# Attention layer, pass that finds the largest edge score: ordering of the Vector engine's reductions across tile trips

A Trainium2 kernel in raw Bass, reviewed for correctness before it was run.

## The reference

~~~python
import numpy as np
import jax
import jax.numpy as jnp
def _softmax(x, axis=-1):
    return jax.nn.softmax(x, axis=axis)
def _gelu(x):
    return jax.nn.gelu(x, approximate=True)
def _silu(x):
    return jax.nn.silu(x)
def _sigmoid(x):
    return jax.nn.sigmoid(x)
def _layernorm(x, axis=-1, eps=1e-05):
    m = jnp.mean(x, axis=axis, keepdims=True)
    v = jnp.var(x, axis=axis, keepdims=True)
    return (x - m) / jnp.sqrt(v + eps)
def _scatter_add(tgt, idx, src, axis=0):
    return tgt.at[idx].add(src)
def _segment_sum(src, seg, n):
    return jax.ops.segment_sum(src, seg, n)
kernel_name = 'mk_gnn_resnorm_d4_gnn_r32_00016c'
def setup_inputs(seed: int=0):
    np.random.seed(seed)
    _w = jnp.asarray
    def _rec_inputs():
        import jax
        import jax.numpy as jnp
        _gk = jax.random.key(seed)
        x = -0.0003713 + 1 * jax.random.normal(jax.random.fold_in(_gk, 1), (3125, 128), jnp.float32)
        src = jax.random.randint(jax.random.fold_in(_gk, 2), (100000,), 0, 3125, jnp.int32)
        dst = jnp.minimum((3125 * jax.random.uniform(jax.random.fold_in(_gk, 3), (100000,)) ** 2.0).astype(jnp.int32), 99999)
        _o = jnp.argsort(dst, stable=True)
        src = src[_o]
        dst = dst[_o]
        edge_weight = jax.random.uniform(jax.random.fold_in(_gk, 13), (100000,), jnp.float32, 0.0, 1)
        return (x, src, dst, edge_weight)
    x, src, dst, edge_weight = _rec_inputs()
    def _L0_gnn_setup():
        import jax, jax.numpy as jnp
        import numpy as np
        N_NODES = 3125
        HOP = 3
        def _spmm(edge_row, edge_col, edge_vals, emb):
            msgs = edge_vals[:, None] * emb[edge_col]
            return jax.ops.segment_sum(msgs, edge_row, num_segments=N_NODES)
        key = jax.random.key(seed)
        k1, k2, k3, k4 = jax.random.split(key, 4)
        n_edges = 100000
        users_emb = jax.random.normal(k1, (N_NODES, 128), dtype=jnp.float32)
        edge_row = jax.random.randint(k2, (n_edges,), 0, N_NODES, dtype=jnp.int64)
        edge_col = jax.random.randint(k3, (n_edges,), 0, N_NODES, dtype=jnp.int64)
        edge_vals = jax.random.uniform(k4, (n_edges,), dtype=jnp.float32)
        return {'users_emb': users_emb, 'edge_row': edge_row, 'edge_col': edge_col, 'edge_vals': edge_vals}
    _L0_gnn_all = _L0_gnn_setup()
    _L0_gnn_in = {k: v for k, v in _L0_gnn_all.items() if k in ()}
    del _L0_gnn_all
    def _L1_gnn_setup():
        import jax, jax.numpy as jnp
        import numpy as np
        N = 3125
        E = 50000
        IN_D = 128
        OUT_D = 32
        H = 4
        NEG_SLOPE = 0.2
        key = jax.random.key(seed)
        k0, k1, k2, k3, k4 = jax.random.split(key, 5)
        features = jax.random.normal(k0, (N, IN_D), dtype=jnp.float32)
        edge_index = jax.random.randint(k1, (2, E), 0, N, dtype=jnp.int32)
        W = jax.random.normal(k2, (OUT_D, IN_D), dtype=jnp.float32) * 0.05
        b = jnp.zeros((OUT_D,), dtype=jnp.float32)
        att_src = jax.random.normal(k3, (H, OUT_D), dtype=jnp.float32) * 0.05
        att_dst = jax.random.normal(k4, (H, OUT_D), dtype=jnp.float32) * 0.05
        return {'features': features, 'W': W, 'b': b, 'att_src': att_src, 'att_dst': att_dst, 'edge_index': edge_index}
    _L1_gnn_all = _L1_gnn_setup()
    _L1_gnn_in = {k: v for k, v in _L1_gnn_all.items() if k in ('W', 'b', 'att_src', 'att_dst')}
    del _L1_gnn_all
    def _L2_gnn_setup():
        import jax, jax.numpy as jnp
        import numpy as np
        N_NODES = 3125
        IN_DIM = 128
        HID_DIM = 128
        N_EDGES = 25000
        BN_EPS = 1e-05
        key = jax.random.key(seed)
        ks = jax.random.split(key, 8)
        x = jax.random.normal(ks[0], (N_NODES, IN_DIM), dtype=jnp.float32)
        edge_index = jax.random.randint(ks[1], (2, N_EDGES), 0, N_NODES, dtype=jnp.int64)
        s1 = 1.0 / np.sqrt(IN_DIM)
        W1 = jax.random.uniform(ks[2], (IN_DIM, HID_DIM), jnp.float32, -s1, s1)
        b1 = jax.random.uniform(ks[3], (HID_DIM,), jnp.float32, -s1, s1)
        gamma = jnp.ones((HID_DIM,), jnp.float32)
        beta = jnp.zeros((HID_DIM,), jnp.float32)
        s2 = 1.0 / np.sqrt(HID_DIM)
        W2 = jax.random.uniform(ks[4], (HID_DIM, HID_DIM), jnp.float32, -s2, s2)
        b2 = jax.random.uniform(ks[5], (HID_DIM,), jnp.float32, -s2, s2)
        return {'x': x, 'edge_index': edge_index, 'W1': W1, 'b1': b1, 'gamma': gamma, 'beta': beta, 'W2': W2, 'b2': b2}
    _L2_gnn_all = _L2_gnn_setup()
    _L2_gnn_in = {k: v for k, v in _L2_gnn_all.items() if k in ('W1', 'b1', 'gamma', 'beta', 'W2', 'b2')}
    del _L2_gnn_all
    def _L3_gnn_setup():
        import jax, jax.numpy as jnp
        import numpy as np
        N_NODES = 50000
        N_EDGES = 12500
        D = 128
        NUM_LAYERS = 3
        DELTA = 4.0
        BN_EPS = 1e-05
        LN_EPS = 1e-05
        STD_EPS = 1e-30
        N_AGG = 4
        N_SCAL = 3
        def _pna_layer(h, src, dst, Mw, Mb, Uw, Ub, bn_g, bn_b, mix_w, mix_b):
            N = h.shape[0]
            msg = jnp.concatenate([h[src], h[dst]], axis=-1) @ Mw.T + Mb
            deg = jax.ops.segment_sum(jnp.ones((msg.shape[0],), msg.dtype), dst, num_segments=N)
            s1 = jax.ops.segment_sum(msg, dst, num_segments=N)
            s2 = jax.ops.segment_sum(msg * msg, dst, num_segments=N)
            mx = jax.ops.segment_max(msg, dst, num_segments=N)
            mn = jax.ops.segment_min(msg, dst, num_segments=N)
            degc = deg[:, None]
            mean = s1 / degc
            var = jax.nn.relu(s2 / degc - mean * mean)
            std = jnp.sqrt(var + STD_EPS)
            agg = jnp.concatenate([mx, mn, std, var], axis=-1)
            logd = jnp.log(deg + 1.0)[:, None]
            h_neigh = jnp.concatenate([agg, agg * (logd / DELTA), agg * (DELTA / logd)], axis=-1)
            u = jnp.concatenate([h, h_neigh], axis=-1) @ Uw.T + Ub
            u = u * jnp.sqrt(1.0 / N)
            mu = jnp.mean(u, axis=0)
            v = jnp.mean((u - mu) ** 2, axis=0)
            u = (u - mu) / jnp.sqrt(v + BN_EPS) * bn_g + bn_b
            out = jax.nn.leaky_relu(u @ mix_w.T + mix_b, 0.01)
            return out + h
        key = jax.random.key(seed)
        ks = jax.random.split(key, 8)
        L = NUM_LAYERS
        s = 0.05
        feat = jax.random.normal(ks[0], (N_NODES, D), jnp.float32)
        src = jax.random.randint(ks[1], (N_EDGES,), 0, N_NODES, dtype=jnp.int32)
        dst = jax.random.randint(ks[2], (N_EDGES,), 0, N_NODES, dtype=jnp.int32)
        u_in = (N_AGG * N_SCAL + 1) * D
        Mw = jax.random.normal(ks[3], (L, D, 2 * D), jnp.float32) * s
        Mb = jnp.zeros((L, D), jnp.float32)
        Uw = jax.random.normal(ks[4], (L, D, u_in), jnp.float32) * s
        Ub = jnp.zeros((L, D), jnp.float32)
        bn_g = jnp.ones((L, D), jnp.float32)
        bn_b = jnp.zeros((L, D), jnp.float32)
        mix_w = jax.random.normal(ks[5], (L, D, D), jnp.float32) * s
        mix_b = jnp.zeros((L, D), jnp.float32)
        ln_g = jnp.ones((L, D), jnp.float32)
        ln_b = jnp.zeros((L, D), jnp.float32)
        return dict(feat=feat, src=src, dst=dst, Mw=Mw, Mb=Mb, Uw=Uw, Ub=Ub, bn_g=bn_g, bn_b=bn_b, mix_w=mix_w, mix_b=mix_b, ln_g=ln_g, ln_b=ln_b)
    _L3_gnn_all = _L3_gnn_setup()
    _L3_gnn_in = {k: v for k, v in _L3_gnn_all.items() if k in ('Mw', 'Mb', 'Uw', 'Ub', 'bn_g', 'bn_b', 'mix_w', 'mix_b', 'ln_g', 'ln_b')}
    del _L3_gnn_all
    return {'x': x, 'src': src, 'dst': dst, 'edge_weight': edge_weight, 'L1_gnn_W': _L1_gnn_in['W'], 'L1_gnn_b': _L1_gnn_in['b'], 'L1_gnn_att_src': _L1_gnn_in['att_src'], 'L1_gnn_att_dst': _L1_gnn_in['att_dst'], 'L2_gnn_W1': _L2_gnn_in['W1'], 'L2_gnn_b1': _L2_gnn_in['b1'], 'L2_gnn_gamma': _L2_gnn_in['gamma'], 'L2_gnn_beta': _L2_gnn_in['beta'], 'L2_gnn_W2': _L2_gnn_in['W2'], 'L2_gnn_b2': _L2_gnn_in['b2'], 'L3_gnn_Mw': _L3_gnn_in['Mw'], 'L3_gnn_Mb': _L3_gnn_in['Mb'], 'L3_gnn_Uw': _L3_gnn_in['Uw'], 'L3_gnn_Ub': _L3_gnn_in['Ub'], 'L3_gnn_bn_g': _L3_gnn_in['bn_g'], 'L3_gnn_bn_b': _L3_gnn_in['bn_b'], 'L3_gnn_mix_w': _L3_gnn_in['mix_w'], 'L3_gnn_mix_b': _L3_gnn_in['mix_b'], 'L3_gnn_ln_g': _L3_gnn_in['ln_g'], 'L3_gnn_ln_b': _L3_gnn_in['ln_b']}
def reference(x, src, dst, edge_weight, L1_gnn_W, L1_gnn_b, L1_gnn_att_src, L1_gnn_att_dst, L2_gnn_W1, L2_gnn_b1, L2_gnn_gamma, L2_gnn_beta, L2_gnn_W2, L2_gnn_b2, L3_gnn_Mw, L3_gnn_Mb, L3_gnn_Uw, L3_gnn_Ub, L3_gnn_bn_g, L3_gnn_bn_b, L3_gnn_mix_w, L3_gnn_mix_b, L3_gnn_ln_g, L3_gnn_ln_b):
    import jax
    import jax.numpy as jnp
    def _L0_gnn_ref(users_emb, edge_row, edge_col, edge_vals):
        import jax, jax.numpy as jnp
        import numpy as np
        N_NODES = 3125
        HOP = 3
        def _spmm(edge_row, edge_col, edge_vals, emb):
            msgs = edge_vals[:, None] * emb[edge_col]
            return jax.ops.segment_sum(msgs, edge_row, num_segments=N_NODES)
        acc = users_emb
        emb = users_emb
        for _ in range(HOP):
            emb = _spmm(edge_row, edge_col, edge_vals, emb)
            acc = acc + emb
        return acc / jnp.asarray(HOP + 1, dtype=users_emb.dtype)
    def _L1_gnn_ref(features, W, b, att_src, att_dst, edge_index):
        import jax, jax.numpy as jnp
        import numpy as np
        N = 3125
        E = 50000
        IN_D = 128
        OUT_D = 32
        H = 4
        NEG_SLOPE = 0.2
        src = edge_index[0]
        dst = edge_index[1]
        Wh = features @ W.T + b
        a_src = Wh @ att_src.T
        a_dst = Wh @ att_dst.T
        e = a_src[src] + a_dst[dst]
        e = jnp.where(e > 0, e, NEG_SLOPE * e)
        e = e - jnp.max(e)
        exp_e = jnp.exp(e)
        denom = jax.ops.segment_sum(exp_e, src, num_segments=N)
        alpha = exp_e / (denom[src] + 1e-16)
        msg = Wh[src][:, None, :] * alpha[:, :, None]
        out = jax.ops.segment_sum(msg, dst, num_segments=N)
        return out.reshape(N, H * OUT_D)
    def _L2_gnn_ref(x, edge_index, W1, b1, gamma, beta, W2, b2):
        import jax, jax.numpy as jnp
        import numpy as np
        N_NODES = 3125
        IN_DIM = 128
        HID_DIM = 128
        N_EDGES = 25000
        BN_EPS = 1e-05
        src = edge_index[0]
        dst = edge_index[1]
        agg = jax.ops.segment_sum(x[src], dst, num_segments=x.shape[0])
        h = agg + x
        h = h @ W1 + b1
        mean = jnp.mean(h, axis=0)
        var = jnp.var(h, axis=0)
        h = (h - mean) * jax.lax.rsqrt(var + BN_EPS) * gamma + beta
        h = jax.nn.relu(h)
        h = h @ W2 + b2
        return jax.nn.relu(h)
    def _L3_gnn_ref(feat, src, dst, Mw, Mb, Uw, Ub, bn_g, bn_b, mix_w, mix_b, ln_g, ln_b):
        import jax, jax.numpy as jnp
        import numpy as np
        N_NODES = 50000
        N_EDGES = 12500
        D = 128
        NUM_LAYERS = 3
        DELTA = 4.0
        BN_EPS = 1e-05
        LN_EPS = 1e-05
        STD_EPS = 1e-30
        N_AGG = 4
        N_SCAL = 3
        def _pna_layer(h, src, dst, Mw, Mb, Uw, Ub, bn_g, bn_b, mix_w, mix_b):
            N = h.shape[0]
            msg = jnp.concatenate([h[src], h[dst]], axis=-1) @ Mw.T + Mb
            deg = jax.ops.segment_sum(jnp.ones((msg.shape[0],), msg.dtype), dst, num_segments=N)
            s1 = jax.ops.segment_sum(msg, dst, num_segments=N)
            s2 = jax.ops.segment_sum(msg * msg, dst, num_segments=N)
            mx = jax.ops.segment_max(msg, dst, num_segments=N)
            mn = jax.ops.segment_min(msg, dst, num_segments=N)
            degc = deg[:, None]
            mean = s1 / degc
            var = jax.nn.relu(s2 / degc - mean * mean)
            std = jnp.sqrt(var + STD_EPS)
            agg = jnp.concatenate([mx, mn, std, var], axis=-1)
            logd = jnp.log(deg + 1.0)[:, None]
            h_neigh = jnp.concatenate([agg, agg * (logd / DELTA), agg * (DELTA / logd)], axis=-1)
            u = jnp.concatenate([h, h_neigh], axis=-1) @ Uw.T + Ub
            u = u * jnp.sqrt(1.0 / N)
            mu = jnp.mean(u, axis=0)
            v = jnp.mean((u - mu) ** 2, axis=0)
            u = (u - mu) / jnp.sqrt(v + BN_EPS) * bn_g + bn_b
            out = jax.nn.leaky_relu(u @ mix_w.T + mix_b, 0.01)
            return out + h
        N = feat.shape[0]
        loops = jnp.arange(N, dtype=src.dtype)
        src_sl = jnp.concatenate([src, loops])
        dst_sl = jnp.concatenate([dst, loops])
        h = feat
        for l in range(NUM_LAYERS):
            h = _pna_layer(h, src_sl, dst_sl, Mw[l], Mb[l], Uw[l], Ub[l], bn_g[l], bn_b[l], mix_w[l], mix_b[l])
            mu = jnp.mean(h, axis=-1, keepdims=True)
            v = jnp.mean((h - mu) ** 2, axis=-1, keepdims=True)
            h = (h - mu) / jnp.sqrt(v + LN_EPS) * ln_g[l] + ln_b[l]
            h = jax.nn.elu(h)
        return h
    edge_index = jnp.stack([src, dst])
    x = _layernorm(x + _L0_gnn_ref(x, src, dst, edge_weight), axis=-1)
    x = _layernorm(x + _L1_gnn_ref(x, L1_gnn_W, L1_gnn_b, L1_gnn_att_src, L1_gnn_att_dst, edge_index), axis=-1)
    x = _layernorm(x + _L2_gnn_ref(x, edge_index, L2_gnn_W1, L2_gnn_b1, L2_gnn_gamma, L2_gnn_beta, L2_gnn_W2, L2_gnn_b2), axis=-1)
    x = _layernorm(x + _L3_gnn_ref(x, src, dst, L3_gnn_Mw, L3_gnn_Mb, L3_gnn_Uw, L3_gnn_Ub, L3_gnn_bn_g, L3_gnn_bn_b, L3_gnn_mix_w, L3_gnn_mix_b, L3_gnn_ln_g, L3_gnn_ln_b), axis=-1)
    return x
_drawn_inputs = setup_inputs
def setup_inputs(seed=0):
    import zlib
    import numpy as np
    out = dict(_drawn_inputs(seed))
    spreads = {'L1_gnn_b': (0.0, 0.1),
     'L2_gnn_gamma': (1.0, 0.2),
     'L2_gnn_beta': (0.0, 0.1),
     'L3_gnn_Mb': (0.0, 0.537),
     'L3_gnn_Ub': (0.0, 0.8),
     'L3_gnn_bn_g': (1.0, 0.2),
     'L3_gnn_bn_b': (0.0, 0.1),
     'L3_gnn_mix_b': (0.0, 0.1),
     'L3_gnn_ln_g': (1.0, 0.2),
     'L3_gnn_ln_b': (0.0, 0.1)}
    factors = {'L1_gnn_att_src': 5.232, 'L2_gnn_b1': 8.0}
    for name, (base, spread) in spreads.items():
        noise = np.random.default_rng([zlib.crc32(name.encode()), seed]).standard_normal(out[name].shape)
        drawn = base * np.exp(spread * noise) if base else spread * noise
        out[name] = jnp.asarray(drawn.astype(out[name].dtype))
    for name, factor in factors.items():
        out[name] = (out[name] * factor).astype(out[name].dtype)
    return out
~~~

## The kernel before

This version failed with a data race:

~~~text
RaceCondition: Single-core race (core 0)
WRITE(gat_best_junk) without proper synchronization with prior op WRITE(gat_best_junk) which is DVE instruction #4255, but this WRITE is only synchronized with DVE instructions through #4254.
Prior Instruction I-4177 : DVE TENSOR_TENSOR_REDUCE_SUB_MAX out=[dt.bfloat16@gat_best_junk_set:[[12800, 128], [1, 3200]], dt.float32@gat_best_now_set:[[8, 128], [1, 1]]] in=[dt.float32@gat_a_dst_set:[[12800, 128], [1, 3200]], dt.float32@gat_pen_set:[[6400, 128], [1, 3200]], -300000000000000000000000000000000000000, 1] isa_opcode=174 verify=True op_name=TENSOR_TENSOR_REDUCE_SUB_MAX rd1_en=True subdim=0 shape=CustomDveShape.TTSS imm2=0.0 row=1 perf_max=0 stateful=False 
Current Instruction I-4184 : DVE TENSOR_TENSOR_REDUCE_SUB_MAX out=[dt.bfloat16@gat_best_junk_set:[[12800, 128], [1, 3200]], dt.float32@gat_best_now_set+4:[[8, 128], [1, 1]]] in=[dt.float32@gat_a_dst_set:[[12800, 128], [1, 3200]], dt.float32@gat_pen_set+3200:[[6400, 128], [1, 3200]], -300000000000000000000000000000000000000, 1] isa_opcode=174 verify=True op_name=TENSOR_TENSOR_REDUCE_SUB_MAX rd1_en=True subdim=0 shape=CustomDveShape.TTSS imm2=0.0 row=1 perf_max=0 stateful=False 
~~~

Parts that the change does not touch are left out, as marked.

~~~python
import concourse.bass as bass
from concourse import mybir
from contextlib import ExitStack
FP32 = mybir.dt.float32
BF16 = mybir.dt.bfloat16
FP16 = mybir.dt.float16
INT32 = mybir.dt.int32
ALU = mybir.AluOpType
ACT = mybir.ActivationFunctionType
AX = mybir.AxisListType
P = 128
N_NODES = 3125
FEAT = 128
NT = -(-N_NODES // P)
NP = NT * P
N_EDGES = 100000
EI = 512
EP = -(-N_EDGES // EI) * EI
ET = EP // P
WIN = 16
CELLS = WIN * NT
NWIN = NP // WIN
PER = P // WIN
STEPS = N_EDGES // P + NWIN
SG = -(-STEPS // P)
CHUNK = 400
NC = NP // CHUNK
BIG = 1e30
# ... lines 29 to 35 left out
def windows_and_steps(nc, io, st):
    with ExitStack() as ctx:
        def sb(name, shape, dt):
            return ctx.enter_context(nc.sbuf_tensor(name, shape, dt))
        def sem(name):
            return ctx.enter_context(nc.semaphore(name))
# ... lines 42 to 76 left out
        psT = [ctx.enter_context(nc.psum_tensor(f"psT{i}", [P, 512], FP32)) for i in range(2)]
# ... lines 78 to 202 left out
def build_adjacency(nc, st):
    RING = 8
    with ExitStack() as ctx:
        def sb(name, shape, dt):
            return ctx.enter_context(nc.sbuf_tensor(name, shape, dt))
        def sem(name):
            return ctx.enter_context(nc.semaphore(name))
# ... lines 210 to 221 left out
        ps = ctx.enter_context(nc.psum_tensor("ps_windows", [P, 4 * 512], FP32))
        ps_t = [ctx.enter_context(nc.psum_tensor(f"ps_t{i}", [P, 512], FP32)) for i in range(2)]
        SUMS = 2 * 512
# ... lines 225 to 234 left out
        TB = -(-NT // 4)
        AHEAD = 2
# ... lines 237 to 364 left out
def signal(nc, st, name):
    if name not in st["signals"]:
        st["signals"][name] = Signal(st["keep"].enter_context(nc.semaphore(name)))
# ... lines 368 to 497 left out
    return buf[:, :].rearrange("p (t f) -> p t f", f=FEAT)
def norm_rows(nc, st, x):
    sig, stats, moments, scale, shift = st["sig"], st["norm_stats"], st["norm_moments"], st["norm_scale"], st["norm_shift"]
    ready, rooted, scaled = sig["to_act"], sig["from_act"], sig["scaled"]
    with nc.Block() as block:
        @block.vector
        def _(dve):
            link = Steps(dve, sig["dve"])
            for t in range(NT):
                last = dve.bn_stats(out=stats[:, t, :], in_=tile(x, t))
            link(last)
            for t in range(NT):
                last = dve.bn_aggr(out=moments[:, t, :], in_=stats[:, t, :])
            last.then_inc(ready.sem, 1)
            dve.wait_ge(rooted.sem, rooted.at(1))
            link(dve.reciprocal(scale[:, :], scale[:, :]))
            dve.scalar_tensor_tensor(shift[:, :], moments[:, :, 0], -1.0, scale[:, :], ALU.mult, ALU.mult).then_inc(scaled.sem, 1)
            dve.wait_ge(scaled.sem, scaled.at(1))
            for t in range(1, NT, 2):
                last = dve.tensor_scalar(tile(x, t), tile(x, t), scale[:, t:t + 1], shift[:, t:t + 1], ALU.mult, ALU.add)
            link(last)
            link.done()
        @block.scalar
        def _(act):
            act.wait_ge(ready.sem, ready.at(1))
            act.activation(scale[:, :], moments[:, :, 1], ACT.Sqrt, bias=st["eps_col"][:, 0:1]).then_inc(rooted.sem, 1)
            act.wait_ge(scaled.sem, scaled.at(1))
            for t in range(0, NT, 2):
                act.activation(tile(x, t), tile(x, t), ACT.Identity, bias=shift[:, t:t + 1], scale=scale[:, t:t + 1])
    ready.passed(1)
    rooted.passed(1)
    scaled.passed(1)
def norm_nodes(nc, st, x, gain, shift):
    sig, work, cols = st["sig"], st["norm_work"], st["node_cols"]
    ready, rooted = sig["to_act"], sig["from_act"]
    real = x[:, 0:N_NODES]
    with nc.Block() as block:
        @block.vector
        def _(dve):
            link = Steps(dve, sig["dve"])
            link(dve.tensor_reduce(cols[:, 0:1], real, AX.X, ALU.add))
            link(dve.tensor_scalar(cols[:, 0:1], cols[:, 0:1], 1.0 / N_NODES, None, ALU.mult))
            dve.tensor_scalar(x[:, :], x[:, :], cols[:, 0:1], None, ALU.subtract).then_inc(ready.sem, 1)
            dve.wait_ge(rooted.sem, rooted.at(1))
            dve.tensor_scalar(cols[:, 2:3], cols[:, 1:2], 1.0 / N_NODES, 1e-5, ALU.mult, ALU.add).then_inc(ready.sem, 1)
            dve.wait_ge(rooted.sem, rooted.at(2))
            link(dve.reciprocal(cols[:, 4:5], cols[:, 3:4]))
            link(dve.tensor_scalar(x[:, :], x[:, :], cols[:, 4:5], gain, ALU.mult, ALU.mult))
            link(dve.tensor_scalar(x[:, :], x[:, :], shift, None, ALU.add))
            link.done()
        @block.scalar
        def _(act):
            act.wait_ge(ready.sem, ready.at(1))
            act.activation(work[:, 0:N_NODES], real, ACT.Square, accum_out=cols[:, 1:2]).then_inc(rooted.sem, 1)
            act.wait_ge(ready.sem, ready.at(2))
            act.sqrt(cols[:, 3:4], cols[:, 2:3]).then_inc(rooted.sem, 1)
    ready.passed(2)
    rooted.passed(2)
def on_vector(nc, st, program):
    with nc.Block() as block:
        @block.vector
        def _(dve):
            link = Steps(dve, st["sig"]["dve"])
            program(dve, link)
            link.done()
def light_hops(nc, io, st):
    sig, x, en, et, acc = st["sig"], st["x"], st["buf_a"], st["buf_b"], st["buf_c"]
    with nc.Block() as block:
        @block.sync
        def _(sp):
            sp.dma_start(over_features(x), io["x_pad"].rearrange("(t p) f -> p t f", p=P)).then_inc(sig["params"].sem, 16)
            sp.wait_ge(sig["params"].sem, sig["params"].at(16))
    sig["params"].passed(16)
    for hop in range(3):
        spread(nc, st, st["AT"], x if hop == 0 else en, et)
        def add_hop(dve, link):
            if hop == 0:
                link(dve.tensor_copy(acc[:, :], et[:, :]))
            else:
                link(dve.tensor_tensor(acc[:, :], acc[:, :], et[:, :], ALU.add))
        if hop < 2:
            flip(nc, st, et, en, add_hop)
        else:
            on_vector(nc, st, add_hop)
    flip(nc, st, acc, en)
    def combine(dve, link):
        link(dve.tensor_tensor(en[:, :], en[:, :], x[:, :], ALU.add))
        link(dve.scalar_tensor_tensor(x[:, :], en[:, :], 0.25, x[:, :], ALU.mult, ALU.add))
    on_vector(nc, st, combine)
    norm_rows(nc, st, x)
HEADS = 4
HD = 32
def attention(nc, io, st):
    sig, x, xt = st["sig"], st["x"], st["buf_a"]
    out = st["buf_b"]
    flip(nc, st, x, xt)
    with ExitStack() as ctx:
        def sb(name, shape, dt=FP32):
            return ctx.enter_context(nc.sbuf_tensor(name, shape, dt))
        w = sb("gat_w", [HD, FEAT])
        att = sb("gat_att", [2 * HEADS, HD])
        bias = sb("gat_b", [HD, 1])
        wt = sb("gat_wt", [P, HD])
        att_t = sb("gat_att_t", [HD, 2 * HEADS])
        att_wide = sb("gat_att_wide", [HD, HEADS, P])
        wh = sb("gat_wh", [P, NT * HD])
        a_src = sb("gat_a_src", [P, NT * HEADS])
        a_dst = sb("gat_a_dst", [P, HEADS, NP])
        best = sb("gat_best", [P, HEADS])
        now = sb("gat_best_now", [P, 2, HEADS])
        best_all = sb("gat_best_all", [P, 4])
        bias_up = sb("gat_bias_up", [P, NT * HEADS])
        bias_down = sb("gat_bias_down", [P, NT * HEADS])
        params, turned, copied, used, ready, back = (sig[k] for k in ("params", "turned", "out", "used", "to_act", "from_act"))
        with nc.Block() as block:
            @block.sync
            def _(sp):
                sp.dma_start(w[:, :], io["L1_gnn_W"]).then_inc(params.sem, 16)
                sp.dma_start(att[0:HEADS, :], io["L1_gnn_att_src"]).then_inc(params.sem, 16)
                sp.dma_start(att[HEADS:2 * HEADS, :], io["L1_gnn_att_dst"]).then_inc(params.sem, 16)
                sp.dma_start(bias[:, :], io["L1_gnn_b"].rearrange("(p a) -> p a", a=1)).then_inc(params.sem, 16)
            @block.tensor
            def _(pe):
                pe.wait_ge(params.sem, params.at(64))
                pe.transpose(st["ps"][0:P, 0, 0:HD], w[:, :], st["ident"][0:HD, 0:HD]).then_inc(turned.sem, 1)
                pe.transpose(st["ps"][0:HD, 1, 0:2 * HEADS], att[:, :], st["ident"][0:2 * HEADS, 0:2 * HEADS]).then_inc(turned.sem, 1)
            @block.vector
            def _(dve):
                link = Steps(dve, sig["dve"])
                dve.wait_ge(turned.sem, turned.at(2))
                link(dve.tensor_copy(wt[:, :], st["ps"][0:P, 0, 0:HD]))
                link(dve.tensor_copy(att_t[:, :], st["ps"][0:HD, 1, 0:2 * HEADS]))
                link(dve.tensor_copy(att_wide[:, :, :], att_t[:, HEADS:2 * HEADS].unsqueeze(2).to_broadcast((HD, HEADS, P))))
                link.done()
        params.passed(64)
        turned.passed(2)
        with nc.sbuf_tensor("gat_wh_t", [HD, NP], FP32) as wh_t:
            linear(nc, st, [(wt[:, :], xt, P)], wh_t, bias=bias[:, 0:1], rows=HD)
            with nc.Block() as block:
                @block.tensor
                def _(pe):
                    for t in range(NT):
                        pe.transpose(st["ps"][:, t // 16, t % 16 * HD:(t % 16 + 1) * HD], tile(wh_t, t, rows=HD), st["ident"][0:HD, 0:HD])
                        last = pe.matmul(st["ps"][:, 2, t * HEADS:(t + 1) * HEADS], tile(wh_t, t, rows=HD), att_t[:, 0:HEADS], start=True, stop=True)
                    last.then_inc(turned.sem, 1)
                    for n in range(HEADS * NC):
                        h, c = divmod(n, NC)
                        if n >= 4:
                            pe.wait_ge(copied.sem, copied.at(n - 3))
                        pe.matmul(st["ps"][:, 4 + n % 4, 0:CHUNK], att_wide[:, h, :], chunk(wh_t, c, HD), start=True, stop=True).then_inc(used.sem, 1)
                @block.scalar
                def _(act):
                    for n in range(HEADS * NC):
                        h, c = divmod(n, NC)
                        act.wait_ge(used.sem, used.at(n + 1))
                        act.copy(a_dst[:, h, c * CHUNK:(c + 1) * CHUNK], st["ps"][:, 4 + n % 4, 0:CHUNK]).then_inc(copied.sem, 1)
                @block.vector
                def _(dve):
                    link = Steps(dve, sig["dve"])
                    dve.wait_ge(turned.sem, turned.at(1))
                    link(dve.tensor_copy(wh[:, 0:16 * HD], st["ps"][:, 0, :]))
                    link(dve.tensor_copy(wh[:, 16 * HD:NT * HD], st["ps"][:, 1, 0:(NT - 16) * HD]))
                    link(dve.tensor_copy(a_src[:, :], st["ps"][:, 2, 0:NT * HEADS]))
                    link.done()
            turned.passed(1)
            used.passed(HEADS * NC)
            copied.passed(HEADS * NC)
        R = 2
        loaded, made, seen = sig["loaded"], sig["picked"], sig["used"]
        with nc.sbuf_tensor("gat_pen", [P, R, NP], FP32) as pen, nc.sbuf_tensor("gat_best_junk", [P, HEADS, NP], BF16) as junk, nc.sbuf_tensor("gat_carrier", [P, 1], FP32) as carrier:
            ring = st["ring"]
            with nc.Block() as block:
                @block.sync
                def _(sp):
                    def load(t, slot, turn):
                        if not isinstance(t, int) or t >= R:
                            sp.wait_ge(made.sem, made.at(t - R + 1))
                        sp.dma_start(ring[:, slot, :], st["C"][bass.ds(t, 1), :, :].rearrange("a p n -> p (a n)")).then_inc(loaded[slot].sem, 16)
                    in_ring(sp, R, load)
                @block.scalar
                def _(act):
                    def penalise(t, slot, turn):
                        act.wait_ge(loaded[slot].sem, loaded[slot].at((turn + 1) * 16))
                        if not isinstance(t, int) or t >= R:
                            act.wait_ge(seen.sem, seen.at((t - R + 1) * HEADS))
                        act.activation(pen[:, slot, :], ring[:, slot, :], ACT.Relu, bias=st["big_col"][:, 0:1], scale=-BIG).then_inc(made.sem, 1)
                    in_ring(act, R, penalise)
                @block.vector
                def _(dve):
                    def add_source(t, slot):
                        dve.wait_ge(seen.sem, seen.at(t * HEADS + HEADS))
                        dve.tensor_tensor(now[:, slot, :], now[:, slot, :], dyn_tile(a_src, t, HEADS), ALU.add).then_inc(sig["dve"].sem, 1)
                    def keep_best(t, slot, before):
                        dve.wait_ge(sig["dve"].sem, sig["dve"].at(before))
                        dve.tensor_tensor(best[:, :], now[:, slot, :], now[:, slot, :] if isinstance(t, int) and t == 0 else best[:, :],
                                          ALU.max).then_inc(sig["dve"].sem, 1)
                    def largest(t, slot, turn):
                        dve.wait_ge(made.sem, made.at(t + 1))
                        has_last = not isinstance(t, int) or t >= 1
                        if has_last:
                            dve.wait_ge(sig["dve"].sem, sig["dve"].at(3 * t - 2))
                        dve.memset(carrier[:, :], 0.0).then_inc(sig["dve"].sem, 1)
                        for h in range(HEADS):
                            dve.tensor_tensor_reduce(out=junk[:, h, :], in0=a_dst[:, h, :], in1=pen[:, slot, :], scale=1.0, scalar=-3e38,
                                                            op0=ALU.subtract, op1=ALU.max, accum_out=now[:, slot, h:h + 1]).then_inc(seen.sem, 1)
                            if has_last and h == 0:
                                add_source(t - 1, 1 - slot)
                            elif has_last and h == 1:
                                keep_best(t - 1, 1 - slot, 3 * t)
                    in_ring(dve, R, largest)
                    add_source(NT - 1, (NT - 1) % R)
                    keep_best(NT - 1, (NT - 1) % R, 3 * NT - 1)
            for slot in range(R):
                loaded[slot].passed(16 * len(range(slot, NT, R)))
            made.passed(NT)
            seen.passed(NT * HEADS)
            sig["dve"].passed(3 * NT)
        pooled = sig["pooled"]
        with nc.Block() as block:
            @block.vector
            def _(dve):
                link = Steps(dve, sig["dve"])
                dve.tensor_reduce(best_all[:, 0:1], best[:, :], AX.X, ALU.max).then_inc(ready.sem, 1)
                dve.wait_ge(pooled.sem, pooled.at(1))
                link(dve.tensor_scalar(best_all[:, 2:3], best_all[:, 1:2], 0.2, None, ALU.mult))
                link(dve.tensor_tensor(best_all[:, 3:4], best_all[:, 1:2], best_all[:, 2:3], ALU.max))
                link(dve.tensor_scalar(bias_up[:, :], a_src[:, :], best_all[:, 3:4], None, ALU.subtract))
                link(dve.tensor_scalar(bias_down[:, :], a_src[:, :], 0.2, best_all[:, 3:4], ALU.mult, ALU.subtract))
                link.done()
            @block.gpsimd
            def _(pool):
                pool.wait_ge(ready.sem, ready.at(1))
                pool.partition_all_reduce(best_all[:, 1:2], best_all[:, 0:1], P, bass.bass_isa.ReduceOp.max).then_inc(pooled.sem, 1)
        ready.passed(1)
        pooled.passed(1)
        R = 3
        down = (xt, st["norm_work"])
        with (nc.sbuf_tensor("gat_exp", [P, 2, NP], FP32) as expd,
              nc.sbuf_tensor("gat_share", [P, 2, NP], FP32) as share, nc.sbuf_tensor("gat_den", [P, 2, 2], FP32) as den,
              nc.sbuf_tensor("gat_message", [P, 2, HD], FP32) as message):
            ring = st["ring"]
            exped, shared, scaled, spent = sig["from_act"], sig["shared"], sig["scaled"], sig["used"]
            with nc.Block() as block:
                @block.sync
                def _(sp):
                    def load(t, slot, turn):
                        if not isinstance(t, int) or t >= R:
                            sp.wait_ge(shared.sem, shared.at((t - R + 1) * HEADS))
                        sp.dma_start(ring[:, slot, :], st["C"][bass.ds(t, 1), :, :].rearrange("a p n -> p (a n)")).then_inc(loaded[slot].sem, 16)
                    in_ring(sp, R, load)
                @block.scalar
                def _(act):
                    def exps(t, slot, turn):
                        for h in range(HEADS):
                            n = t * HEADS + h
                            if not isinstance(n, int) or n >= 2:
                                act.wait_ge(shared.sem, shared.at(n - 1))
                            act.activation(expd[:, h % 2, :], a_dst[:, h, :], ACT.Exp, bias=bias_up[:, bass.ds(n, 1)])
                            act.activation(down[h % 2][:, :], a_dst[:, h, :], ACT.Exp, bias=bias_down[:, bass.ds(n, 1)], scale=0.2).then_inc(exped.sem, 1)
                    in_ring(act, R, exps)
                @block.vector
                def _(dve):
                    def guard_sum(n, par):
                        dve.wait_ge(shared.sem, shared.at(n + 1))
                        dve.tensor_scalar(den[:, par, 0:1], den[:, par, 0:1], 1e-16, None, ALU.add).then_inc(sig["dve"].sem, 1)
                    def scale_message(t, n, par, guarded, inverted):
                        dve.wait_ge(sig["dve"].sem, sig["dve"].at(guarded))
                        dve.reciprocal(den[:, par, 1:2], den[:, par, 0:1]).then_inc(sig["dve"].sem, 1)
                        dve.wait_ge(sig["dve"].sem, sig["dve"].at(inverted))
                        dve.tensor_scalar(message[:, par, :], dyn_tile(wh, t, HD), den[:, par, 1:2], None, ALU.mult).then_inc(scaled.sem, 1)
                    def shares(t, slot, turn):
                        dve.wait_ge(loaded[slot].sem, loaded[slot].at((turn + 1) * 16))
                        for h in range(HEADS):
                            n = t * HEADS + h
                            par = h % 2
                            has_last = not isinstance(n, int) or n >= 1
                            if has_last:
                                guard_sum(n - 1, 1 - par)
                            dve.wait_ge(exped.sem, exped.at(n + 1))
                            dve.tensor_tensor(expd[:, par, :], expd[:, par, :], down[par][:, :], ALU.max).then_inc(sig["dve"].sem, 1)
                            if has_last:
                                scale_message(t if h else t - 1, n - 1, 1 - par, 3 * n - 1, 3 * n + 1)
                            else:
                                dve.wait_ge(sig["dve"].sem, sig["dve"].at(1))
                            if not isinstance(n, int) or n >= 2:
                                dve.wait_ge(spent.sem, spent.at(n - 1))
                            dve.scalar_tensor_tensor(share[:, par, :], expd[:, par, :], 1.0, ring[:, slot, :], ALU.min, ALU.mult,
                                                     accum_out=den[:, par, 0:1]).then_inc(shared.sem, 1)
                    in_ring(dve, R, shares)
                    last_head = NT * HEADS - 1
                    guard_sum(last_head, last_head % 2)
                    scale_message(NT - 1, last_head, last_head % 2, 3 * NT * HEADS - 1, 3 * NT * HEADS)
                @block.tensor
                def _(pe):
                    def sums(t, slot, turn):
                        for h in range(HEADS):
                            n = t * HEADS + h
                            pe.wait_ge(scaled.sem, scaled.at(n + 1))
                            for c in range(NC):
                                last = pe.matmul(banks(st)[h * HD:(h + 1) * HD, c, :], message[:, h % 2, :], share[:, h % 2, c * CHUNK:(c + 1) * CHUNK],
                                                 start=isinstance(t, int) and t == 0, stop=isinstance(t, int) and t == NT - 1)
                            last.then_inc(spent.sem, 1)
                    in_ring(pe, R, sums)
            for slot in range(R):
                loaded[slot].passed(16 * len(range(slot, NT, R)))
            for s, n in ((exped, NT * HEADS), (shared, NT * HEADS), (scaled, NT * HEADS), (spent, NT * HEADS), (sig["dve"], 3 * NT * HEADS)):
                s.passed(n)
    empty_alone(nc, st, out)
    flip(nc, st, out, xt)
    on_vector(nc, st, lambda dve, link: link(dve.tensor_tensor(x[:, :], x[:, :], xt[:, :], ALU.add)))
    norm_rows(nc, st, x)
def isomorphism(nc, io, st):
    sig, x = st["sig"], st["x"]
    agg, ht = st["buf_a"], st["buf_b"]
    with nc.sbuf_tensor("gin_w", [P, 2, P], FP32) as w, nc.sbuf_tensor("gin_vecs", [P, 4], FP32) as vecs:
        params = sig["params"]
        with nc.Block() as block:
            @block.sync
            def _(sp):
                sp.dma_start(w[:, 0, :], io["L2_gnn_W1"]).then_inc(params.sem, 16)
                sp.dma_start(w[:, 1, :], io["L2_gnn_W2"]).then_inc(params.sem, 16)
                for i, name in enumerate(("L2_gnn_b1", "L2_gnn_gamma", "L2_gnn_beta", "L2_gnn_b2")):
                    sp.dma_start(vecs[:, i:i + 1], io[name].rearrange("(p a) -> p a", a=1)).then_inc(params.sem, 16)
                sp.wait_ge(params.sem, params.at(96))
        params.passed(96)
        spread(nc, st, st["C"], x, agg)
        flip(nc, st, x, ht)
        on_vector(nc, st, lambda dve, link: link(dve.tensor_tensor(agg[:, :], agg[:, :], ht[:, :], ALU.add)))
        linear(nc, st, [(w[:, 0, :], agg, P)], ht, bias=vecs[:, 0:1])
        norm_nodes(nc, st, ht, vecs[:, 1:2], vecs[:, 2:3])
        on_vector(nc, st, lambda dve, link: link(dve.tensor_scalar(ht[:, :], ht[:, :], 0.0, None, ALU.max)))
        linear(nc, st, [(w[:, 1, :], ht, P)], agg, bias=vecs[:, 3:4], func=ACT.Relu)
        flip(nc, st, agg, ht)
        on_vector(nc, st, lambda dve, link: link(dve.tensor_tensor(x[:, :], x[:, :], ht[:, :], ALU.add)))
        norm_rows(nc, st, x)
LAYERS = 3
UB = 13
WB = 2 + UB + 1
NAMES = ("Mb", "Ub", "bn_g", "bn_b", "mix_b", "ln_g", "ln_b")
class Layer:
    def __init__(self, wts, vecs, layer):
        self.wts, self.vecs, self.layer = wts, vecs, layer
    def weight(self, i):
        return self.wts[:, self.layer, i * P:(i + 1) * P]
    def vec(self, name):
        i = NAMES.index(name) * LAYERS + self.layer
        return self.vecs[:, i:i + 1]
def prepare_layers(nc, io, st):
    sig = st["sig"]
    GROUPS = LAYERS * WB // 4
    with ExitStack() as ctx:
        def sb(name, shape, dt=FP32):
            return ctx.enter_context(nc.sbuf_tensor(name, shape, dt))
        def sem(name):
            return ctx.enter_context(nc.semaphore("pre_" + name))
        raw = sb("raw_w", [P, LAYERS, WB * P])
        raw_vecs = sb("raw_vecs", [len(NAMES) * LAYERS, P])
        ends = sb("ends_rows", [NT, 2, P])
        scalers = sb("scaler_rows", [NT, 3, P])
        work = sb("ends_work", [NT, 3, P])
        no_edge_row = sb("no_edge_row", [1, 2, FEAT])
        s_ends, s_vecs, s_flat, s_wide, s_rest = (sem(n) for n in ("ends", "vecs", "scalers_stored", "scalers_in", "rest"))
        s_raw = [sem(f"raw{i}") for i in range(LAYERS)]
        s_turn, s_copy, s_chain, s_ready, s_log, s_fill = (sem(n) for n in ("turned", "copied", "chain", "ready", "log", "filled"))
        with nc.Block() as block:
            @block.sync
            def _(sp):
                for i, lo in enumerate((P, P - 1)):
                    sp.dma_start(ends[:, i, :], st["node_ends"][lo:lo + NP].rearrange("(t p) -> t p", p=P)).then_inc(s_ends, 16)
                for i, name in enumerate(NAMES):
                    sp.dma_start(raw_vecs[i * LAYERS:(i + 1) * LAYERS, :], io["L3_gnn_" + name]).then_inc(s_vecs, 16)
                for layer in range(LAYERS):
                    sp.dma_start(raw[:, layer, 0:2 * P], io["L3_gnn_Mw"][layer, :, :]).then_inc(s_raw[layer], 16)
                    sp.dma_start(raw[:, layer, 2 * P:(2 + UB) * P], io["L3_gnn_Uw"][layer, :, :]).then_inc(s_raw[layer], 16)
                    sp.dma_start(raw[:, layer, (2 + UB) * P:WB * P], io["L3_gnn_mix_w"][layer, :, :]).then_inc(s_raw[layer], 16)
                with nc.allow_non_contiguous_dma(reason="each edge tile's indices become a column"):
                    sp.dma_start(st["src_cols"][:, 0:ET], io["src_cols"]).then_inc(sig["src_in"].sem, 16)
                sp.wait_ge(s_ready, 2)
                sp.dma_start(st["scalers"].rearrange("i (t p) -> t i p", p=P), scalers[:, :, :]).then_inc(s_flat, 16)
                sp.wait_ge(s_flat, 16)
                for i, name in enumerate(("recip_deg", "amplify", "attenuate")):
                    sp.dma_start(st[name][:, :], st["scalers"][i:i + 1, :].to_broadcast((P, NP))).then_inc(s_wide, 16)
                sp.wait_ge(s_fill, 2)
                sp.dma_start(st["extremes"][EP:EP + 1, :], no_edge_row[:, :, :].rearrange("a i f -> a (i f)")).then_inc(s_rest, 16)
                sp.wait_ge(sig["src_in"].sem, 16)
                sp.wait_ge(s_wide, 48)
                sp.wait_ge(s_rest, 16)
            @block.gpsimd
            def _(pool):
                pool.memset(st["src_cols"][:, ET:ET + GU * TILES_IN], 0)
                pool.memset(no_edge_row[:, 0, :], -BIG).then_inc(s_fill, 1)
                pool.memset(no_edge_row[:, 1, :], BIG).then_inc(s_fill, 1)
            @block.vector
            def _(dve):
                link = Chain(dve, s_chain)
                dve.wait_ge(s_ends, 32)
                link(dve.tensor_tensor(work[:, 0, :], ends[:, 0, :], ends[:, 1, :], ALU.subtract))
                dve.tensor_scalar(work[:, 0, :], work[:, 0, :], 1.0, None, ALU.add).then_inc(s_ready, 1)
                link(dve.tensor_tensor(work[:, 1, :], ends[:, 0, :], ends[:, 1, :], ALU.is_equal))
                link(dve.tensor_scalar(work[:, 1, :], work[:, 1, :], float(EP), None, ALU.mult))
                link(dve.scalar_tensor_tensor(work[:, 2, :], ends[:, 0, :], -1.0, work[:, 1, :], ALU.add, ALU.max))
# ... lines 899 to 929 left out
GROUP = 4
NG = -(-NT // GROUP)
# ... lines 932 to 992 left out
TILES_IN = EI // P
GSTEPS = EP // EI
GU = 4
SPANS = 7
SPAN = -(-N_NODES // SPANS // 2) * 2
TURNS = GSTEPS // SPANS // GU
assert TURNS * GU * SPANS == GSTEPS and (TURNS - 1) * GU + 1 == NT and SPAN * SPANS <= NP
def extremes_and_sums(nc, st, layer, par, pn, pt, qt, update):
    with ExitStack() as ctx:
        def sb(name, shape, dt=FP32):
            return ctx.enter_context(nc.sbuf_tensor(f"{name}{layer}", shape, dt))
# ... lines 1004 to 1023 left out
        IN, BACK, SUM = 0, 2, 6
        s_idx, s_scan, s_turn, s_back, s_rows, s_zero = (sem(n) for n in ("idx", "scanned", "turned", "turned_back", "rows", "zeroed"))
        s_pow, s_sum, s_span, s_std, s_part, s_both = (sem(n) for n in ("powers", "tile_summed", "span_chain", "span_std", "span_product", "weights_added"))
        TAKEN = 12
# ... lines 1028 to 1055 left out
        with nc.Block() as block:
# ... lines 1057 to 1219 left out
            def _(sp):
# ... lines 1221 to 1238 left out
                LATE = 3
# ... lines 1240 to 1249 left out
def leave_layer(nc, st, par, p_rows, pt, update, spare):
    sig, ps, ht, ident = st["sig"], st["ps"], st["h_t"], st["ident"]
    layer = par.layer
    with ExitStack() as ctx:
        def sb(name, shape, dt=FP32):
            return ctx.enter_context(nc.sbuf_tensor(f"{name}{layer}", shape, dt))
# ... lines 1256 to 1465 left out
def principal_layer(nc, st, layer):
    par = Layer(st["layer_w"], st["vecs"], layer)
    qt = st["norm_work"]
    with nc.sbuf_tensor(f"p_n{layer}", [P, NP], FP32) as pn, nc.sbuf_tensor(f"p_t{layer}", [P, NP], FP32) as pt, \
            nc.sbuf_tensor(f"update{layer}", [P, NP], FP32) as update:
# ... lines 1471 to 1473 left out
def finish(nc, st, out):
    x, ht, ps = st["x"], st["h_t"], st["ps"]
    stats, moments, scale, shift = st["norm_stats"], st["norm_moments"], st["norm_scale"], st["norm_shift"]
    with ExitStack() as ctx:
        def sem(name):
            return ctx.enter_context(nc.semaphore("out_" + name))
# ... lines 1480 to 1531 left out
RING = 3
def program(nc, io, out, kind="Internal"):
    st = {"signals": {}}
    def dram(name, shape, dt=FP32):
        st[name] = nc.dram_tensor(name, shape, dt, kind=kind).ap()
# ... lines 1537 to 1544 left out
    with ExitStack() as ctx:
        st["keep"] = ctx
        def sb(name, shape, dt=FP32):
            st[name] = ctx.enter_context(nc.sbuf_tensor(name, shape, dt))
# ... lines 1549 to 1554 left out
        with nc.sbuf_tensor("steps", [P, 3, SG * P], FP32) as steps:
# ... lines 1556 to 1562 left out
        st["ps"] = ctx.enter_context(nc.psum_tensor("ps", [P, 8, 512], FP32))
        sig = st["sig"] = {k: Signal(ctx.enter_context(nc.semaphore("sig_" + k))) for k in
                           ("used", "picked", "out", "turned", "to_act", "from_act", "params", "dve", "act", "pooled", "shared", "scaled", "src_in")}
        sig["loaded"] = [Signal(ctx.enter_context(nc.semaphore(f"sig_loaded{i}"))) for i in range(RING)]
# ... lines 1567 to 1570 left out
        with nc.sbuf_tensor("buf_a", [P, NP], FP32) as a, nc.sbuf_tensor("buf_b", [P, NP], FP32) as b, nc.sbuf_tensor("ring", [P, RING, NP], FP32) as ring:
            st["buf_a"], st["buf_b"], st["ring"] = a, b, ring
            with nc.sbuf_tensor("buf_c", [P, NP], FP32) as c:
# ... lines 1574 to 1586 left out
_PARAMS = ["L1_gnn_W", "L1_gnn_b", "L1_gnn_att_src", "L1_gnn_att_dst", "L2_gnn_W1", "L2_gnn_b1", "L2_gnn_gamma", "L2_gnn_beta",
# ... lines 1588 to 1608 left out
def kernel(**inputs):
# ... lines 1610 to 1613 left out
    io = {name: nc.dram_tensor("in_" + name, list(a.shape), mybir.dt.from_np(a.dtype), kind="ExternalInput").ap() for name, a in arrays.items()}
    out = nc.dram_tensor("out", [N_NODES, FEAT], FP32, kind="ExternalOutput").ap()
# ... lines 1616 to 1619 left out
~~~

## The change

The pass walks the 25 source tiles. For each of the four heads it reduces `a_dst - pen` by maximum with a fused subtract-and-max instruction, whose elementwise output goes to the scratch tensor `gat_best_junk`. The source term and the running maximum of the previous tile are slipped between the current tile's reductions so that the Vector engine stays busy. The change makes each trip wait on `seen` for all the reductions of earlier trips before it starts, so that the scratch rows and result columns they wrote can be written again.

~~~diff
--- before.py
+++ after.py
@@ -694,8 +694,9 @@
                     def largest(t, slot, turn):
                         dve.wait_ge(made.sem, made.at(t + 1))
                         has_last = not isinstance(t, int) or t >= 1
                         if has_last:
+                            dve.wait_ge(seen.sem, seen.at(t * HEADS))
                             dve.wait_ge(sig["dve"].sem, sig["dve"].at(3 * t - 2))
                         dve.memset(carrier[:, :], 0.0).then_inc(sig["dve"].sem, 1)
                         for h in range(HEADS):
                             dve.tensor_tensor_reduce(out=junk[:, h, :], in0=a_dst[:, h, :], in1=pen[:, slot, :], scale=1.0, scalar=-3e38,
~~~

## The check

The check is the build for the chip, then a run in the instruction-level simulator with its race detector on. The run must end, and the outputs must be finite and agree with the reference within bounds. The ways it can end:

A. it passes
B. a data race: two accesses to the same memory (SBUF, PSUM or DRAM) that nothing orders, a PSUM bank conflict among them
C. a semaphore race: a wait that different increments can meet, or an increment or clear that is not ordered with a wait and can change what the wait sees
D. deadlock or hang: instructions wait on each other for ever, whether the build finds the cycle, the simulator stops, or the run times out
E. NaN or inf turns up in an output or on the way
F. wrong values: finite, but they differ from the reference by more than the check allows
G. a read of memory that was never written or still holds another tile's data, or an access out of bounds
H. the build refuses the kernel: no space, an operand or instruction that the hardware rules do not allow, or a check of the builder such as low-precision accumulation
I. the chip stops the program with an error

## The review, before the run

**The reported race.** The earlier failure was trip 1, head 0 writing `junk[:, 0, :]` over trip 0, head 0. The only same-engine wait was `sig["dve"].at(3 * t - 2)`, which is 1 at t=1, the `carrier` memset of trip 0. That memset precedes the reduction, which fits "through #4254". The new `dve.wait_ge(seen.sem, seen.at(t * HEADS))` asks for 4 at t=1. `seen` gains one per reduction, so 4 is reached only by trip 0, head 3. At trip t all 4t earlier reductions are done, which covers `junk[:, h, :]` for every h.

**Deadlock.** The awaited increments come from reductions issued earlier on the same queue. Their own inputs wait on `made >= t`, already met. ACT waits for `seen >= (t-1)*4` before trip t, which DVE reaches after trip t-2. No cycle appears.

**Counts on `sig["dve"]`.**
- Trip 0 adds 1. Each later trip adds 3: memset 3t-1, `add_source(t-1)` 3t, `keep_best(t-1)` 3t+1.
- The entry wait 3t-2 is therefore `keep_best(t-2)`, or memset 0 at t=1.
- `keep_best(t - 1, 1 - slot, 3 * t)` waits for its own `add_source`.
- After 25 trips the count is 73. The tail makes 74 and 75, and its wait is 3*25-1 = 74. `passed(3 * NT)` agrees.

**`now`.** Reductions of trip t write `now[:, slot, h]`, last touched by trip t-2's reductions, `add_source(t-2)` and `keep_best(t-2)`. The first is covered by `seen`, the other two by dve >= 3t-2. `add_source(t-1)` uses the other slot after `seen >= 4t`, so all four columns have landed.

**`best`.** The write in trip t follows dve >= 3t, past the previous write at 3t-2. At t=0 it takes `now` for both inputs, so nothing unwritten is read.

**`carrier`.** Successive memsets are ordered by dve >= 3t-2, which is at or past 3(t-1)-1.

**`pen` and `ring`.** ACT rewrites a `pen` slot after the four readers of trip t-2. DVE reads after `made >= t+1`. SP refills a ring slot after `made >= t-1`, so ACT has finished reading it.

**Semaphore races.** Only DVE increments `seen` and `sig["dve"]` in this block. The other users of `sig["used"]` are in separate blocks, with their counts passed on. Every wait is greater-or-equal on a count that only rises.

**Register form.** `seen.at(t * HEADS)` has the same form as the existing `seen.at(t * HEADS + HEADS)`. Instruction numbers 4177 to 4184 fit four reductions, two standalone waits, a memset and the next reduction. A third wait therefore adds no load to any one instruction.

**End of the block.** The last `keep_best` has no wait behind it, and the next block reads `best` in `tensor_reduce`. This relies on the block boundary completing each engine's work. The earlier run supports that. The last four ACT copies into `a_dst` are awaited by nobody, yet trip 0, head 3 read them without a report before the detector stopped.

**Following attention loop.** For head n the guard is 3n-1, the maximum 3n and the reciprocal 3n+1, ending at 300 = 3*25*4. `den`, `message` and `share` reuse is covered by `shared` and `spent`. Heads accumulate on separate 32-partition quadrants. As the Trainium skill's page "PSUM — Partial Sum Buffer" states, a clear covers the bank only on the quadrants written, so the heads do not clear one another.

**Numerics.** Penalties are 0 or 1e30 and the seed is -3e38, so nothing overflows. `junk` is bf16 but never read; the maximum goes to fp32 `now`. The shift cancels in the softmax, apart from the clamp at 1. Empty rows give a denominator of 1e-16 against zero shares.

**Least trusted place.** The hand-over of the final `best` across the block boundary, together with the later code that the failed run never reached.

Chances: A 0.82, B 0.07, C 0.01, D 0.02, E 0.01, F 0.04, G 0.01, H 0.01, I 0.01.

Forecast: A.

## The result

The version passed the check.

## Why

The two runs differ by one line. Without it the detector stops at I-4184. With it the run ends, no race is reported, and the values agree with the reference.

**The scratch row `junk[:, 0, :]`.**
- Both reported instructions write `gat_best_junk_set` at offset 0, which is head 0. One reads `gat_pen_set` and the other `gat_pen_set+3200`, so they use slots 0 and 1.
- They are seven instructions apart: the other three reductions, two waits and the memset lie between them. A later trip would also hold the four instructions of `add_source` and `keep_best`, so the pair is trip 0 and trip 1.
- At t=1 the old entry wait `sig["dve"].at(3 * t - 2)` asked for 1, the memset just before trip 0's head 0. That matches "only synchronized with DVE instructions through #4254".
- `dve.wait_ge(seen.sem, seen.at(t * HEADS))` now asks for 4, which trip 0's four reductions supply.

**Heads 1 to 3.** These were already ordered. In trip t, `add_source(t - 1, 1 - slot)` comes right after head 0 and waits for `(t-1)*4+4 = 4t`. The change adds a wait for the same count before head 0, the one head which that wait had missed. For t of 2 or more the old entry wait already asks for `keep_best(t-2)`, which stands behind trip t-1's head 0 in the queue. Going by the detector's word "through", that covers it, so the gap was trip 1's head 0 (not run).

**The count itself.** 4t reductions stand before the wait in the queue, so it can be met. With `t * HEADS + HEADS` the waiter would be DVE at the top of trip t. The reductions it needed would lie after it in the same queue, so DVE would wait for itself for ever (not run). With `(t - 1) * HEADS` the count at t=1 is 0 and the reported race returns (not run).

**`now`.** Trip t's reductions write the slot that `add_source(t-2)` and `keep_best(t-2)` used. The `sig["dve"]` count after trip t-1 is 3t-2, made by `keep_best(t-2)` for t of 2 or more. The older wait, which stays, asks for exactly that. Heads 2 and 3 of trip t-1 stand behind both instructions in the queue, so going by the detector's word "through" the new wait would cover them as well (not run).

**`best` and `carrier`.** `keep_best(t - 1, 1 - slot, 3 * t)` waits beyond 3t-2, the previous write of `best` for t of 2 or more. For those trips the previous memset is 3t-4, below the entry wait; at t=1 it is 1, which is what the entry wait asks for.

**`pen` and `ring`.** ACT waits `seen.at((t - R + 1) * HEADS)`, which is 4(t-1), all readers up to trip t-2. SP waits for `made` at t-1 before it refills a slot. Neither line changed.

**Totals.** One increment in trip 0, three in each of 24 more trips and two in the tail give 75, equal to `3 * NT`. The new line adds a wait and no increment, so no `passed` figure moves.

**What the evidence does not settle.** No run leaves out any of the other waits, so their necessity rests on the code. In the printed block `junk` is written and never read, so the race may never have changed a value; the failed run stopped at the report. The cost in time of the earlier wait is not shown.

## On a chip

The pass shows that the accesses are ordered under the simulator's rules and that the values are right there; nothing shown ran on a chip. The custom reduction with its bf16 scratch output and fp32 result, and the timing of the extra wait, remain open.

## The review in hindsight

The forecast was right. The deciding step was reading the old wait as a number: at t=1 it is 1, the `carrier` memset, which fits "#4254". Setting the new count, 4t, against the reductions already issued then closed both the race and the deadlock question.

The review credits the new wait with covering `junk[:, h, :]` for every h. That is true, but it does not separate head 0 from the rest. `add_source` already waits for 4t between head 0 and head 1, so among the `junk` writes of a trip only head 0 could be uncovered, and going by the detector's word "through" it was so in trip 1 alone. Seeing this shows how small the repair had to be.

"Penalties are 0 or 1e30" also leans on the content of `big_col`, which is set in lines left out. The matching values support it only indirectly. The chosen weak place, the hand-over of `best` at the block boundary, produced no report.

## What to carry to other kernels

When a race report names two instructions of one engine, turn every wait before the second into a number for that trip and find which instruction supplies it. A scratch output that nobody reads still needs its rewrites ordered for the race detector. When a wait on a count that only the same engine raises is moved or added, check that enough increments stand before it in the same queue, and that older waits guarding other buffers stay. The Trainium skill's page "VectorE: DVE Perf Modes" likewise says that the drain between Vector instructions does not make a same-engine read after a write safe.
